# A change to a kernel

A Trainium2 kernel in raw Bass for eight cores. Each change is traced through the code before it is run; then its result is given, and at the end why.

## The inputs

The reference program's inputs, by name, type and shape, before any split over the cores:

~~~text
L0_attn_u: float32 [8, 512, 128]
L0_attn_W_in: float32 [772, 128]
L0_attn_conv_w: float32 [512, 1, 4]
L0_attn_conv_b: float32 [512]
L0_attn_W_rxbc: float32 [512, 256]
L0_attn_W_rdt: float32 [4, 256]
L0_attn_dt_bias: float32 [4]
L0_attn_A_log: float32 [4]
L0_attn_D_param: float32 [4]
L0_attn_norm_w: float32 [256]
L0_attn_W_out: float32 [128, 256]
L0_ffn_centroids: float32 [8, 128]
L0_ffn_ln_g: float32 [8, 128]
L0_ffn_ln_b: float32 [8, 128]
L0_ffn_w1: float32 [8, 512, 128]
L0_ffn_b1: float32 [8, 512]
L0_ffn_w2: float32 [8, 128, 512]
L0_ffn_b2: float32 [8, 128]
L1_attn_Wq: float32 [128, 128]
L1_attn_Wk: float32 [128, 128]
L1_attn_Wv: float32 [128, 128]
L1_ffn_cn_w1: float32 [128, 128]
L1_ffn_cn_b1: float32 [128]
L1_ffn_cn_w2: float32 [128, 64]
L1_ffn_cn_b2: float32 [64]
L1_ffn_cn_w3: float32 [64, 32]
L1_ffn_cn_b3: float32 [32]
L1_ffn_cn_w4: float32 [32, 1]
L1_ffn_cn_b4: float32 [1]
L1_ffn_gc_w1: float32 [128, 64]
L1_ffn_gc_b1: float32 [64]
L1_ffn_gc_w2: float32 [64, 32]
L1_ffn_gc_b2: float32 [32]
L1_ffn_gc_w3: float32 [32, 1]
L1_ffn_gc_b3: float32 [1]
L1_ffn_adaptive_range: float32 [1]
L2_attn_W_kqv: float32 [384, 128]
L2_ffn_gate_w: float32 [16, 128]
L2_ffn_w_gate: float32 [16, 128, 64]
L2_ffn_w_up: float32 [16, 128, 64]
L2_ffn_w_down: float32 [16, 64, 128]
L2_ffn_sw_gate: float32 [128, 64]
L2_ffn_sw_up: float32 [128, 64]
L2_ffn_sw_down: float32 [64, 128]
L3_attn_q_w: float32 [128, 128]
L3_attn_q_b: float32 [128]
L3_attn_k_w: float32 [128, 128]
L3_attn_k_b: float32 [128]
L3_attn_v_w: float32 [128, 128]
L3_attn_v_b: float32 [128]
L3_attn_out_w: float32 [128, 128]
L3_attn_out_b: float32 [128]
L3_attn_rel_embed: float32 [40, 16]
L3_attn_gru_const: float32 [1, 16, 1, 1]
L3_attn_gru_w: float32 [8, 8]
L3_attn_gru_b: float32 [8]
L3_ffn_W_exp: float32 [128, 512]
L3_ffn_b_exp: float32 [512]
L3_ffn_up_weights: float32 [9, 256, 2, 2]
L3_ffn_up_bias: float32 [512]
L3_ffn_down_weights: float32 [9, 256, 2, 2]
L3_ffn_W_con: float32 [512, 128]
L3_ffn_b_con: float32 [128]
L3_ffn_down_bias: float32 [128]
~~~

## The kernel

This version passes the check below. Parts that the changes do not touch are left out, as marked.

~~~python
from contextlib import ExitStack, contextmanager
import numpy as np
import concourse.bass as bass
from concourse import mybir
F32 = mybir.dt.float32
ACT = mybir.ActivationFunctionType
ALU = mybir.AluOpType
AX = mybir.AxisListType
P = 128
CORES = 8
NT = 512
TOK = NT
CK = TOK // P
# ... lines 14 to 23 left out
def signals(nc, *names):
    with ExitStack() as ctx:
        own = {n: ctx.enter_context(nc.semaphore(n)) for n in names}
# ... lines 27 to 34 left out
HALVES = [slice(h * TOK // 2, (h + 1) * TOK // 2) for h in range(2)]
HALF = TOK // 2
NORM = ("x_out", "n_centred", "n_squared", "n_var", "n_ln", "n_rstd", "n_out")
def norm_on_tensor(pe, s, mem, x, banks, outs_per_half):
    ps = mem["ps"]
# ... lines 40 to 46 left out
def norm_on_scalar(act, s, mem, banks):
    ps, sq, rs = mem["ps"], mem["n_sq"], mem["n_rs"]
# ... lines 49 to 51 left out
    for h, cols in enumerate(HALVES):
# ... lines 53 to 55 left out
        act.activation(rs[:, cols], rs[:, cols], ACT.Exp, scale=-0.5).then_inc(s["n_rstd"], 1)
def norm_on_vector(dve, s, mem, dst, banks):
    for h, cols in enumerate(HALVES):
        dve.wait_ge(s["n_rstd"], h + 1)
        dve.tensor_tensor(dst[:, cols], mem["ps"][banks[h]][:, 0:HALF], mem["n_rs"][:, cols], ALU.mult).then_inc(s["n_out"], 1)
NE = 8
FT = 4
NHM = 4
# ... lines 64 to 71 left out
W_PARTS = 3
# ... lines 73 to 76 left out
def layer0(nc, mem, A, x1, xn, f, pb, bias_dram, prepared, later):
    with ExitStack() as ctx:
        def sb(name, shape, dt=F32):
            return ctx.enter_context(nc.sbuf_tensor("l0_" + name, shape, dt))
# ... lines 81 to 83 left out
        m = dict(
            w_r=sb("w_r", [P, W_PARTS, 2, 4 * P], BF16), w_rdt=sb("w_rdt", [P, 2, W_PARTS, NHM], BF16), Yb=sb("Yb", [P, 2, 1 + TOK], BF16), dtb=sb("dtb", [P, CK * NHM]), a_neg=sb("a_neg", [P, CK * NHM]),
# ... lines 86 to 88 left out
            GM=sb("GM", [P, CK, NHM, P]), lda_upto=sb("lda_upto", [P, CK, NHM, P]), dtx=sb("dtx", [P, CK, DI]), dtxe=sb("dtxe", [P, CK - 1, DI]),
            S=sb("S", [P, CK - 1, DI]), E=sb("E", [P, 2, TOK]), t1=sb("t1", [P, 2, TOK]), g=sb("g", [P, 2, TOK]), rs=sb("rs", [P, TOK]),
# ... lines 91 to 94 left out
        mix = mixture_memory(sb, pb[:, :, :].rearrange("p h c -> p (h c)"), mem, A, xn, gff)
        mix["coef_dram"] = nc.dram_tensor("moe_coef", (NE, TOK), F32, kind="Internal").ap()
        routed = prepared
        if True:
            with ExitStack() as setup:
                def own_sb(name, shape, dt=F32):
                    return setup.enter_context(nc.sbuf_tensor("l0_" + name, shape, dt))
# ... lines 102 to 106 left out
                w_raw = mix["cbc"][:, 0:2, :]
                wdt_raw = own_sb("wdt_raw", [P, 2, NHM])
                prepare = prepare_memory(lambda name, shape: setup.enter_context(nc.sbuf_tensor("l3_" + name, shape, F32)), m)
                setup_stage(nc, mem, A, x0, m, start, mix, f, prepare, bias_dram, prepared, w_in, w_dt, raw, conv_w, conv_b, vec, w_out, w_raw, wdt_raw)
            out = dict(worst=worst, flag=flag, w_out=w_out, x0=x0, x1=x1, xn=xn, gate=gff, scaled=mix["sq"])
            recurrence(nc, mem, [start] * START_SWEEPS + [m] * SWEEPS, out, mix, prepared["experts_loaded"], routed, later)
# ... lines 113 to 122 left out
def halved(t):
# ... lines 124 to 126 left out
    return half.rearrange(f"p ({' '.join(dims)}) -> p {' '.join(dims)}", **dict(zip(dims[:-1], t.shape[1:-1])))
def starting_weights(pool, m, start):
# ... lines 129 to 136 stand in the diff
    k, side = g // 2, g % 2
    return [(FT3 * g + b, k, side, b, k if side == UP else INNER - 1 - k) for b in range(FT3)]
def block_of(k, side, b):
    return FT3 * (2 * k + side) + b
def across(dve, s, done, step, coef, stage_coef, far, src, dst, width):
    for b in range(FT3):
        dve.tensor_scalar(dst[:, b, 0:width], src[:, b, 0:width], coef(0, stage_coef, b), None, ALU.mult).then_inc(s["scaled_across"], 1)
    for b in range(FT3):
        dve.wait_ge(s["scaled_across"], FT3 * step + b + 1)
        dve.scalar_tensor_tensor(dst[:, b, 0:width], src[:, b ^ far, 0:width], coef(1, stage_coef, b), dst[:, b, 0:width], ALU.mult, ALU.add).then_inc(s[done], 1)
def setup_stage(nc, mem, A, x0, m, start, w, f, memory, bias_dram, signal, w_in, w_dt, raw, conv_w, conv_b, vec, w_out, w_raw, wdt_raw):
    ps = mem["ps"]
    pin, zs, xn = m["pin"], m["zs"], w["xn"]
    aff, affx, ea, key, rank, coef_e = (w[n] for n in ("aff", "affx", "ea", "key", "rank", "coef"))
    up, down, tmp, swap, mats, coef, rel_embed, onehot, rows = (memory[k] for k in ("up", "down", "tmp", "swap", "mats", "coef", "rel_embed", "onehot", "rows"))
# ... lines 152 to 193 stand in the diff
            sp.dma_start(mem["centre"][:, :], A["centre"]).then_inc(s["centre_loaded"], 16)
            sp.dma_start(coef[:, :, :, :, :], A["l3_coef"]).then_inc(s["down_loaded"], 16)
            sp.dma_start(down[:, :, :], A["l3_down"]).then_inc(s["down_loaded"], 16)
            sp.dma_start(swap[:, :, :], A["swap"]).then_inc(s["swap_loaded"], 16)
            sp.dma_start(up[:, :, :], A["l3_up"]).then_inc(s["up_loaded"], 16)
            for dst, src in w["loads"][:MIX_FIRST]:
                sp.dma_start(dst, src).then_inc(signal["moe_loaded"], 16)
            for dst, src in ((w_in[:, :, :], A["w_in"]), (conv_w[:, :, :], A["conv_w"]), (conv_b[:, :], A["conv_b"])):
                sp.dma_start(dst, src).then_inc(s["in_loaded"], 16)
            sp.dma_start(mem["ident"][:, :], A["ident"]).then_inc(s["ident_loaded"], 16)
            for dst, src in ((vec[:, :], A["vec"]), (w_raw, A["w_r"]), (wdt_raw[:, :, :], A["w_rdt"]), (w_out[:, :, :], A["w_out"]), (w_dt[:, :], A["w_dt"]),
                             (m["dtb"][:, :], A["dt_bias"]), (m["a_neg"][:, :], A["A_log"]), (m["upto"][:, :], A["upto"]), (m["after"][:, :], A["after"])):
# ... lines 206 to 218 stand in the diff
            sp.dma_start(bias_dram, rows[:, :]).then_inc(signal["bias_stored"], 16)
            sp.wait_ge(signal["bias_stored"], 16)
        LOADED = 16 * 9
        @block.gpsimd
        def _(pool):
# ... lines 224 to 227 left out
            for r in raw:
                pool.memset(r[:, 0:3], 0.0).then_inc(s["raw_zero"], 1)
# ... lines 230 to 237 stand in the diff
                pool.wait_ge(s["wdt"], 2 * part + 1)
                pool.tensor_copy(m["w_rdt"][:, :, part, :], wdt_raw[:, :, :]).then_inc(s["wdt"], 1)
# ... lines 240 to 251 stand in the diff
                if k >= 3:
                    pe.wait_ge(s["newest"], k - 2)
                pe.matmul(ps[IN_BANK[k]][:, :], w_in[:, k, :], xn[:, :], start=True, stop=True).then_inc(s["projected"], 1)
            def bias_row(c):
# ... lines 256 to 258 left out
                else:
                    pe.wait_ge(s["row_done"], c)
                pe.matmul(ps[ROW_BANK][0:NH, :], rel_embed[:, :], onehot[:, c * 512:(c + 1) * 512], start=True, stop=True).then_inc(s["row_mm"], 1)
# ... lines 262 to 264 left out
            norm_on_tensor(pe, s, mem, x0, NORM_BANKS, 0)
            pe.wait_ge(s["up_loaded"], 16)
# ... lines 267 to 303 stand in the diff
            last.then_inc(s["dt_mm"], 1)
            mix(pe, 7)
            bias_row(1)
            for g in range(8, GROUPS_OF_BLOCKS):
                mix(pe, g)
        @block.scalar
        def _(act):
            def projected(k):
                act.wait_ge(s["projected"], k + 1)
                act.activation(raw[k][:, 3:], ps[IN_BANK[k]][:, :], ACT.Copy).then_inc(s["moved_in"], 1)
                act.activation(pin[:, k, :], ps[IN_BANK[k]][:, :], ACT.Identity, scale=conv_w[:, k, 3:4], bias=conv_b[:, k:k + 1]).then_inc(s["newest"], 1)
            def row_moved(c):
                act.wait_ge(s["row_mm"], c + 1)
                act.activation(rows[:, c * 512:(c + 1) * 512], ps[ROW_BANK][0:NH, :], ACT.Copy).then_inc(s["row_done"], 1)
            act.preload_act_table_set("natural_log_exp_and_others")
            act.wait_ge(s["set"], 2)
# ... lines 320 to 327 stand in the diff
            act.activation(ea[:, :, :], aff[:, :, :], ACT.Exp, scale=-1.0).then_inc(s["ea_done"], 1)
# ... lines 329 to 335 stand in the diff
            act.activation(w["rstd"], w["rstd"], ACT.Exp, scale=-0.5).then_inc(s["ln_rs"], 1)
            act.wait_ge(s["pick_mm"], 1)
# ... lines 338 to 359 stand in the diff
                act.activation(zs[:, j, :], ps[IN_BANK[4 + j]][:, :], ACT.Silu).then_inc(s["z_done"], 1)
            act.preload_act_table_set("natural_log_exp_and_others")
        @block.vector
        def _(dve):
# ... lines 364 to 374 left out
            def down_coef(which, st, b):
                return coef[:, DOWN, OWN if which == 0 else INTO, st, b:b + 1]
            dve.wait_ge(s["down_loaded"], 32)
            across(dve, s, "across", 0, down_coef, NST - 1, 1 << (NST - 1 - INNER), down, tmp, P)
            dve.wait_ge(s["across"], FT3)
# ... lines 380 to 384 left out
            dve.tensor_tensor(w["xh"], xn[:, :], ps[MEAN_BANK][:, :], ALU.subtract).then_inc(s["ln_c"], 1)
            dve.wait_ge(s["aff_mm"], 1)
            dve.tensor_copy(aff[:, :, :], ps[SMALL_BANK][:, 0:CK * NE].rearrange("p (t e) -> p t e", t=CK)).then_inc(s["a1"], 1)
            dve.wait_ge(s["a1"], 1)
            dve.tensor_reduce(affx[:, :], aff[:, :, :], AX.X, ALU.max).then_inc(s["mx"], 1)
            dve.wait_ge(s["mx"], 1)
            dve.tensor_tensor(key[:, :, :], aff[:, :, :], affx[:, :, None].to_broadcast([P, CK, NE]), ALU.is_equal).then_inc(s["eq"], 1)
            dve.wait_ge(signal["moe_loaded"], 16 * MIX_FIRST)
# ... lines 393 to 397 left out
            dve.tensor_tensor(key[:, :, :], key[:, :, :], affx[:, :, None].to_broadcast([P, CK, NE]), ALU.is_equal).then_inc(s["oh"], 1)
# ... lines 399 to 410 left out
            dve.wait_ge(s["ln_c"], 1)
            dve.wait_ge(s["ln_rs"], 1)
            dve.tensor_tensor(w["xh"], w["xh"], w["rstd"], ALU.mult).then_inc(s["xh_done"], 1)
# ... lines 414 to 416 left out
            for h in range(2):
                dve.tensor_scalar(w_raw[:, h, :], w_raw[:, h, :], vec[:, 2 + h:3 + h], None, ALU.mult).then_inc(s["scaled"], 1)
# ... lines 419 to 430 left out
def hidden_input(act, w, e):
    t = w["h"][:, e, :] if e < FT else w["tmp"][e % 2]
    return act.activation(t, w["xh"], ACT.Identity, scale=w["ln_g"][:, e:e + 1], bias=w["ln_b"][:, e:e + 1])
def mixture_memory(sb, lent, mem, A, xn, gff):
    w = dict(xn=xn, gff=gff)
    at = 0
    for name, shape in (("w1", (NE, FT * P)), ("w2", (NE, FT, P)), ("cbc", (NE, TOK)), ("h", (FT, TOK))):
# ... lines 438 to 441 left out
    w.update(
        xe=sb("xe", [P, NE, TOK]), xh=mem["ln_xc"][:, :, :].rearrange("p k t -> p (k t)"),
        sq=mem["ln_sq"][:, :, :].rearrange("p k t -> p (k t)"), rstd=mem["ln_rs"][:, :, :].rearrange("p k t -> p (k t)"),
        cent=sb("cent", [P, NE]), ln_g=sb("ln_g", [P, NE]), ln_b=sb("ln_b", [P, NE]), b1=sb("b1", [NE, FT * P]), b2=sb("b2", [P, NE]),
        rank=sb("rank", [P, CK, NE]), aff=sb("aff", [P, CK, NE]), affx=sb("affx", [P, CK]), ea=sb("ea", [P, CK, NE]), key=sb("key", [P, CK, NE]),
        coef=sb("coef", [P, CK, NE]), coefT=sb("coefT", [NE, TOK]), pickT=sb("pickT", [NE, TOK]))
    w["tmp"] = (w["sq"], w["rstd"])
    w["loads"] = [(w["cent"][:, :], A["cent"]), (w["rank"][:, :, :], A["rank"]), (w["ln_g"][:, :], A["ln_g"]), (w["ln_b"][:, :], A["ln_b"]),
                  (w["b1"][:, :], A["b1"]), (w["b2"][:, :], A["b2"]), (w["w1"][:, :, :], A["w1"]), (w["w2"][:, :, :, :], A["w2"])]
    return w
MIX_FIRST = 4
# ... lines 453 to 461 stand in the diff
def finished(done):
    return [n for n in range(FT) if UPS * (n + 1) - 1 in done], [e for e in range(NE) if ALL_UPS + FT * (e + 1) - 1 in done]
def weighable(k):
    return range(max(0, units(k, "head").stop - ALL_UPS) // FT) if k in FILL else range(NE)
def newly_weighable(k):
    return weighable(k)[len(weighable(k - 1)) if k else 0:]
PER_SWEEP = dict(dt_mm=1, pre_mm=4, dt_sum=1, dt_pre=1, pre_done=4, dtr_done=1, act_done=4, g_mm=1, bT_mm=1, bT_done=1, xT_mm=1, dt_w_done=4,
                 dt_abs_done=1, dt_exp=1, dt_log=1, dt_done=1, lda_done=1, small_mm=1, small_moved=1, small_done=1, upto_done=4,
                 rep_done=1, d_mm=4, decay_done=4, Gm_done=1, GM_done=4, dtx_done=4, dt_end_done=1, dtxe_done=3, e_mm=2, E_done=2, st_mm=3, s_mul=2,
# ... lines 471 to 477 stand in the diff
    ps = mem["ps"]
    LAST = len(sweeps) - 1
    from_zero = w is not None
    def is_low(k):
        return "low" in sweeps[k]
# ... lines 483 to 501 left out
    def per_head(a, c):
        return a[:, c * NHM:(c + 1) * NHM][:, :, None].to_broadcast([P, NHM, HF])
# ... lines 504 to 507 left out
    with stage(nc, *PER_SWEEP, *(MIXED if w else ()), *(ENDING if out else ())) as (block, s):
        def need(engine, name, k, i):
            engine.wait_ge(s[name], count(name, k, i))
        if w is not None:
# ... lines 512 to 518 stand in the diff
        @block.tensor
        def _(pe):
            def unit(n):
                if n < ALL_UPS:
                    f, e = n // UPS, n % UPS
                    bank = ps[UP_BANKS[f % 2]]
# ... lines 525 to 531 stand in the diff
                else:
                    e, f = (n - ALL_UPS) // FT, (n - ALL_UPS) % FT
                    if f == 0 and e >= 2:
                        pe.wait_ge(s["weighted"], e - 1)
                    pe.wait_ge(s["h_done"], FT if e or f == FT - 1 else max(f + 1, FT - 1 + e % 2))
                    last = pe.matmul(ps[UP_BANKS[e % 2]][:, :], w["w2"][:, e, f, :], w["h"][:, f, :], start=(f == 0), stop=(f == FT - 1))
                    if f == FT - 1:
                        last.then_inc(s["down_mm"], 1)
            def fill(k, place):
                if w is not None:
                    for n in units(k, place):
                        unit(n)
            def sweep(k, m):
                w_r, w_rdt, Yb, av, lda, lda_upto, bT, dtx, dtxe, S, GM = (m[n] for n in (
                    "w_r", "w_rdt", "Yb", "act", "lda", "lda_upto", "bT", "dtx", "dtxe", "S", "GM"))
                fed = k or not from_zero
# ... lines 548 to 552 left out
                def feed_back(q):
                    if k:
                        need(pe, "fed_back", k - 1, q + 1)
                    for n, p in enumerate(PRE):
                        for h in range(2):
                            for part in range(parts):
                                last = pe.matmul(ps[n][:, HALVES[q]], w_r[:, part, h, p * P:(p + 1) * P], Yb[:, h, HALVES[q]],
                                                 start=(h == 0 and part == 0), stop=(h == 1 and part == parts - 1), skip_group_check=True)
                        if q:
# ... lines 562 to 567 stand in the diff
                        for h in range(2):
# ... lines 569 to 571 left out
                if w is not None and k == 0:
                    pe.wait_ge(loaded, 16 * (len(w["loads"]) - MIX_FIRST))
                fill(k, "head")
                need(pe, "lda_done", k, 1)
                pe.matmul(small_bank[:, 0:HN], m["after"][:, :], lda[:, :], start=True, stop=True)
                pe.matmul(small_bank[:, HN:2 * HN], m["ones"][:, :], lda[:, :], start=True, stop=True).then_inc(s["small_mm"], 1)
                def log_decays(c):
                    need(pe, "upto_done", k, c + 1)
                    if c >= 2:
                        need(pe, "decay_done", k, c - 1)
                    elif fed:
# ... lines 583 to 590 stand in the diff
                    last = turn(ps[4][:, chunk(c)], av[:, B_T, chunk(c)])
                last.then_inc(s["bT_mm"], 1)
                need(pe, "act_done", k, 2)
# ... lines 594 to 599 stand in the diff
                    need(pe, "act_done", k, 3 + j)
# ... lines 601 to 606 stand in the diff
                def chunk_state(c):
# ... lines 608 to 639 left out
                def mean_square(q):
                    need(pe, "sq_done", k, q + 1)
                    need(pe, "s_done", k, q + 2)
                    for j in range(2):
                        last = pe.matmul(ps[4 + q][:, 0:HALF], m["ones"][:, :], m["t1"][:, j, HALVES[q]], start=(j == 0), stop=(j == 1))
                    last.then_inc(s["ms_mm"], 1)
                own_chunks(0)
                past_chunks(0)
# ... lines 648 to 656 stand in the diff
            if True:
                g = sweeps[LAST]["g"]
# ... lines 659 to 664 left out
                pe.transpose(ps[1][0:1, 0:P], out["worst"][:, :], mem["ident"][:, :]).then_inc(s["worst_mm"], 1)
# ... lines 666 to 674 stand in the diff
                cols = HALVES[j]
                pool.tensor_tensor(sweeps[k]["Y"][:, :, cols], sweeps[k]["Y"][:, :, cols], sweeps[k]["Yb"][:, :, 1 + cols.start:1 + cols.stop], ALU.add).then_inc(s["y_kept"], 1)
            def add_expert(e):
                pool.wait_ge(s["weighted"], e + 1)
# ... lines 679 to 685 stand in the diff
                    pool.tensor_tensor(m["lda_upto"][:, c, :, :], m["upto"][:, None, :].to_broadcast([P, NHM, P]),
                                       m["lda"][:, c * NHM:(c + 1) * NHM][:, :, None].to_broadcast([P, NHM, P]), ALU.mult).then_inc(s["upto_done"], 1)
                pool.tensor_copy(m["lda_rep"][:, :, :], m["lda"][:, NHM:][:, :, None].to_broadcast([P, HN - NHM, HF])).then_inc(s["rep_done"], 1)
                if k and not is_low(k - 1):
# ... lines 690 to 704 stand in the diff
                if e < NE - 1:
# ... lines 706 to 709 left out
        def _(act):
            def hidden(f):
                act.wait_ge(s["up_mm"], f + 1)
                act.activation(w["h"][:, f, :], ps[UP_BANKS[f % 2]][:, :], ACT.Relu).then_inc(s["h_done"], 1)
            def filled(k, place):
                if w is not None:
                    for f in finished(units(k, place))[0]:
                        hidden(f)
# ... lines 718 to 723 stand in the diff
                need(act, "dt_w_done", k, 4)
                act.activation(dt_abs[:, :], dt_w[:, :], ACT.Abs).then_inc(s["dt_abs_done"], 1)
                need(act, "dt_abs_done", k, 1)
                act.activation(dt_abs[:, :], dt_abs[:, :], ACT.Exp, scale=-1.0).then_inc(s["dt_exp"], 1)
# ... lines 728 to 730 left out
                filled(k, "head")
                for n, p in enumerate(PRE):
                    if fed:
                        need(act, "pre_done", k, n + 1)
                    act.activation(av[:, p, :], (av if fed and is_low(k) else m["pin"])[:, p, :], ACT.Silu).then_inc(s["act_done"], 1)
# ... lines 736 to 738 left out
                for c in range(CK):
                    if c == 2:
                        need(act, "bT_mm", k, 1)
                        act.activation(m["bT"][:, :, :].rearrange("p c n -> p (c n)"), ps[4][:, 0:BT_COLS], ACT.Copy).then_inc(s["bT_done"], 1)
                    need(act, "d_mm", k, c + 1)
                    act.activation(m["decay"][:, c, :, :].rearrange("p h t -> p (h t)"), ps[D_BANK[c]][:, :], ACT.Exp).then_inc(s["decay_done"], 1)
                filled(k, "cross")
                for q in range(2):
                    need(act, "e_mm", k, q + 1)
                    act.activation(E[:, :, PAST[q]], past(q), ACT.Exp).then_inc(s["E_done"], 1)
# ... lines 749 to 758 stand in the diff
                        act.activation(m["Y"][:, j, :], m["Yb"][:, j, 1:], ACT.Copy).then_inc(s["y_kept"], 1)
                filled(k, "own")
# ... lines 761 to 771 stand in the diff
                if w is not None:
# ... lines 773 to 778 left out
                t1, Yb = sweeps[LAST]["t1"], sweeps[LAST]["Yb"]
                for q, cols in enumerate(HALVES):
                    act.wait_ge(s["diff"], q + 1)
                    act.activation(Yb[:, :, 1 + cols.start:1 + cols.stop], t1[:, :, cols], ACT.Copy).then_inc(s["fed_back"], 1)
        @block.vector
        def _(dve):
            def weigh(e):
                dve.wait_ge(s["down_mm"], e + 1)
                dve.wait_ge(routed["spread"], 16)
                if e >= 2:
                    dve.wait_ge(s["summed"], e - 1)
                dve.scalar_tensor_tensor(w["tmp"][e % 2], ps[UP_BANKS[e % 2]][:, :], w["b2"][:, e:e + 1], w["cbc"][:, e, :],
                                         ALU.add, ALU.mult).then_inc(s["weighted"], 1)
            def sweep(k, m):
                fed = k or not from_zero
# ... lines 794 to 858 left out
                def decay_times_BC(c):
                    need(dve, "decay_done", k, c + 1)
                    dve.tensor_tensor(GM[:, c, :, :], decay[:, c, :, :], Gm[:, c, :][:, None, :].to_broadcast([P, NHM, P]), ALU.mult).then_inc(s["GM_done"], 1)
# ... lines 862 to 879 left out
                def fed_back(q):
                    cols = HALVES[q]
                    after = slice(1 + cols.start, 1 + cols.stop)
                    scale = rs[:, cols][:, None, :].to_broadcast([P, 2, HALF])
                    need(dve, "rs_done", k, q + 1)
                    need(dve, "g_done", k, q + 1)
                    if low:
                        dve.tensor_tensor(m["Yb"][:, :, after], g[:, :, cols], scale, ALU.mult).then_inc(s["fed_back"], 1)
# ... lines 888 to 929 left out
                    dve.tensor_tensor(out["scaled"][:, cols], ps[0][:, cols], out["gate"][:, cols], ALU.mult).then_inc(s["scaled"], 1)
# ... lines 931 to 944 left out
def layout_l0(i, A):
    A["x0"] = i["L0_attn_u"].transpose(0, 2, 1)
    order = [3, 2, 0, 1]
    W = i["L0_attn_W_in"]
# ... lines 949 to 971 left out
def layer1(nc, mem, x, xn, xb, W, f, stacks, all_loaded, bias_loads, lent_load):
    with ExitStack() as ctx:
        def sb(name, shape, dt=F32):
            return ctx.enter_context(nc.sbuf_tensor("l1_" + name, shape, dt))
# ... lines 976 to 984 left out
def attend_and_couple(nc, mem, x, xn, xb, W, f, t, stacks, all_loaded, bias_loads, lent_load):
    ps = mem["ps"]
# ... lines 987 to 999 left out
    with stage(nc, *NORM, "scaled_across", "across", "up_turned", "up_done", "up_read", "gm_done", "half_done", "arc_done", "base_done", "gc_mm", "gc_act", "mm", "acted", "twisted", "fixed_done", "tw_done", "read",
# ... lines 1001 to 1012 left out
        def _(pe):
            def layer(c, l, chunks=range(PIECES)):
                for k in chunks:
# ... lines 1016 to 1022 left out
                    src = xn[:, HALVES[k]] if l == 0 else hid[0:rows[l - 1], k, :]
# ... lines 1024 to 1200 left out
                    dve.tensor_tensor(g[:, k - 1, :], g[:, k - 1, :], ps[tile_bank[k - 1]][:, 0:P], ALU.mult).then_inc(s["scaled"], 1)
# ... lines 1202 to 1244 left out
def cut_part(act, s, t, side, part, copy=ACT.Copy):
# ... lines 1246 to 1253 left out
def parts_in_dram(nc, name):
    return (nc.dram_tensor(name + "_q", (PARTS, HD, NH, NT), mybir.dt.bfloat16, kind="Internal").ap(),
            nc.dram_tensor(name + "_k", (HD, PARTS, NH, NT), mybir.dt.bfloat16, kind="Internal").ap())
# ... lines 1257 to 1290 left out
SCORE_BANKS, TURN_BANKS, OUT_BANK = (0, 1, 2, 6), (3, 4, 7), 5
RING_TILES = 7
NBUF, NTURN, LEAD = len(SCORE_BANKS), len(TURN_BANKS), len(SCORE_BANKS) - 1
# ... lines 1294 to 1312 left out
def copy_out(engine, n, s, mem, t, causal):
# ... lines 1314 to 1318 left out
    src = mem["ps"][TURN_BANKS[n % NTURN]][:, 0:k].rearrange("p (j q) -> p j q", q=P)
    dst = t["PT"][:, m % 2, c, 0:k // P, :]
# ... lines 1321 to 1324 left out
def heads_on_tensor(pe, s, mem, t, stacks, signal, causal, last_bank_free=None):
    ps, vm, PT, sc = mem["ps"], t["vm"], t["PT"], t["sc"]
# ... lines 1327 to 1370 left out
        last = pe.transpose(mem["ps"][3][0:NH, i * P:(i + 1) * P], t["rinv"][:, i, :], mem["ident"][:, :])
# ... lines 1372 to 1434 left out
            dve.tensor_tensor_reduce(sc[:, n % RING_TILES, 0:k], mem["ps"][SCORE_BANKS[n % NBUF]][:, 0:k], b, 1.0, 3e38, ALU.add, ALU.min,
                                     nmax[:, n:n + 1]).then_inc(s["sc_done"], 1)
# ... lines 1437 to 1444 left out
    return dict(sc=sc, gb=gb, f32=sc[:, 0:2, :], vb=sc[:, 2, :].rearrange("p (j e) -> p j e", j=TILES), rb=gb[:, 0, :], rT=gb[0:NH, 1, :],
                parts=sb("parts", [P, 2, PARTS, NT], mybir.dt.bfloat16), vm=sb("vm", [P, GROUPS, TILES, P]), PT=sb("PT", [P, 2, GROUPS, TILES, P]),
                nmax=sb("nmax", [P, NH * TILES]), rsum=sb("rsum", [P, TILES, NH]), rinv=sb("rinv", [P, TILES, NH]))
def layer2(nc, mem, x, xn, xa, W, stacks, lent_loaded):
    ps = mem["ps"]
    NE, TOPK, NPAIR = 16, 8, 8
    with ExitStack() as ctx:
        def sb(name, shape, dt=F32):
            return ctx.enter_context(nc.sbuf_tensor("l2_" + name, shape, dt))
# ... lines 1454 to 1456 left out
        wq, wk, wv, spread, gate_w, wg, wu, wd = (W[k] for k in (
# ... lines 1458 to 1475 left out
        with stage(
# ... lines 1477 to 1499 left out
            def _(pe):
                def up(e):
# ... lines 1502 to 1508 left out
                def down(e):
# ... lines 1510 to 1665 left out
                    dve.tensor_tensor(sq[:, CHUNKS[k]], sq[:, CHUNKS[k]], sat[:, CHUNKS[k]], ALU.mult).then_inc(s["scaled"], 1)
# ... lines 1667 to 1691 left out
FT3 = H3 // P
NST = 9
INNER = 7
# ... lines 1695 to 1698 left out
    return dict(w_up=sb("w_up", [P, H3]), w_down=sb("w_down", [P, FT3, P]), hbias=sb("hbias", [P, FT3]))
def prepare_memory(sb, lent):
# ... lines 1701 to 1705 left out
    up, down, tmp = view("g", FT3, P + 1), view("rs", FT3, P), view("S", FT3, P + 1)
    swap = view("act", INNER, P)
    mats = lent["GM"]
# ... lines 1709 to 1712 left out
    return dict(up=up, down=down, tmp=tmp, swap=swap, mats=mats, coef=coef, rel_embed=rel_embed, onehot=onehot, rows=rows)
# ... lines 1714 to 1721 left out
def layer3(nc, mem, x, xn, W, stacks, f, pb, prepared, out):
    ps = mem["ps"]
    with ExitStack() as ctx:
        def sb(name, shape, dt=F32):
            return ctx.enter_context(nc.sbuf_tensor("l3_" + name, shape, dt))
        sat, fout = sb("sat", [P, TOK]), sb("fout", [P, TOK])
        wq, wk, wv, wo, bvec, gw, gb, gconst, flip, spread = (W[k] for k in (
# ... lines 1729 to 1740 left out
        with stage(
# ... lines 1742 to 1760 left out
            def _(pe):
                def up(i):
# ... lines 1763 to 1874 left out
                    dve.tensor_tensor(sat[:, CHUNKS[k]], sat[:, CHUNKS[k]], fout[:, CHUNKS[k]], ALU.mult).then_inc(s["scaled"], 1)
                    dve.wait_ge(s["scaled"], NCHK + k + 1)
                    dve.tensor_tensor(x[:, CHUNKS[k]], x[:, CHUNKS[k]], sat[:, CHUNKS[k]], ALU.add).then_inc(s["x_out"], 1)
def layout_l3(i, A):
# ... lines 1879 to 1897 left out
    up = np.concatenate([i["L3_ffn_W_exp"].T, i["L3_ffn_b_exp"][:, None]], axis=1)
# ... lines 1899 to 1902 left out
    j, st = np.arange(H3)[None, :], np.arange(NST)[:, None]
    side = (j >> st) & 1
# ... lines 1905 to 1915 left out
def shared_memory(nc, ctx, A):
    def sb(name, shape, dt=F32):
        return ctx.enter_context(nc.sbuf_tensor(name, shape, dt))
    mem = dict(
        ps=[ctx.enter_context(nc.psum_tensor(f"bank{i}", [P, 512], F32)) for i in range(8)],
# ... lines 1921 to 1928 left out
def program(nc, A, out):
    with ExitStack() as ctx:
# ... lines 1931 to 1936 left out
        W = {n: ctx.enter_context(nc.sbuf_tensor("w_" + n, list(A[n].shape), F32)) for n in LATER}
        later = [(W[n][tuple(slice(None) for _ in A[n].shape)], A[n], prepared["weights_loaded"]) for n in LATER if n != LENT]
        f["up_inner"] = W[LENT][:, :, :].rearrange("p a b -> p (a b)")[:, 0:FT3 * (P + 1)].rearrange("p (a b) -> p a b", a=FT3)
        pb = ctx.enter_context(nc.sbuf_tensor("l3_position_bias", [P, NH, PBW], F32))
# ... lines 1941 to 1970 left out
~~~

## The check

Each version is built for the chip and then run in the instruction-level simulator with its race detector on. The run must end, and the outputs must be finite and agree with the reference within bounds. A version can fail by a data race, a semaphore race, a deadlock, NaN or inf, wrong values, a read of memory that it has not written, or a refusal by the build. The simulator fills memory that was never written with NaN and refuses most reads of bytes that still belong to an earlier tile. The race detector takes semaphore waits and drains, with what follows from them, as order. Queue order serves between TensorE's matmuls and transposes, except in the row-tile case below; on another engine it does not order a compute instruction's write after an earlier compute instruction's read, whatever the distance. It also counts as data races, when nothing orders them, two engines on one PSUM bank and 32-partition quadrant, reads included; two matmuls from different row tiles of one tiling mode into one bank and quadrant; and two Pool instructions in which different Q7 cores both read or both write the same 16 partitions, the cores being counted from each operand's start partition. A wait on an engine's compute instruction covers its earlier compute instructions. Most reads of SBUF or PSUM bytes last written under another tensor's name are refused, padding included.

## Change 1, to the kernel above

~~~diff
--- before.py
+++ after.py
@@ -129,8 +129,8 @@
     for k in START_WEIGHTS[1:]:
         whole = tuple(slice(None) for _ in m[k].shape)
         pool.tensor_copy(start[k][whole], m[k][whole])
-ROUTED = ("pick_done", "pick_stored", "pick_spread", "ct_done", "stored", "spread", "t_ready")
-BUTTERFLY_BANKS = (5, 6, 7)
+ROUTED = ("rest", "xe_done", "pick_done", "pick_stored", "pick_spread", "ct_done", "stored", "spread", "t_ready")
+BUTTERFLY_BANKS = ((6, 7), (4, 5))
 OWN, FROM, INTO = 0, 1, 2
 UP, DOWN = 0, 1
 def butterfly_blocks(g):
@@ -152,42 +152,42 @@
     GROUPS_OF_BLOCKS = 2 * INNER
     NORM_BANKS = (0, 1, 2, 3)
     IN_BANK = (0, 1, 2, 0, 1, 2)
-    MEAN_BANK, SMALL_BANK, ROW_BANK = 4, 3, 0
+    MEAN_BANK, SMALL_BANK, ROW_BANK = 3, 3, 0
     def width(side):
         return P + 1 if side == UP else P
     with stage(nc, *NORM, "x_loaded", "centre_loaded", "ident_loaded", "down_loaded", "swap_loaded", "up_loaded", "rows_loaded", "in_loaded", "mixer_loaded", "set",
-               "crossed_up", "crossed_down", "mixed", "moved", "across", "scaled_across", "row_mm", "row_done",
+               "crossed_up", "crossed_down", "mixed", "moved", "across", "scaled_across", "row_mm", "row_done", "r_parts",
                "raw_zero", "expd", "scaled", "projected", "dt_mm", "moved_in", "newest", "conv", "ln_mm", "ln_c", "ln_sq", "ln_ln", "ln_rs", "xh_done",
                "aff_mm", "a1", "ea_done", "a2", "mx", "eq", "k2", "oh", "coef_done", "pick_mm", "ct_mm", "wdt", "z_done") as (block, s):
         crossed = ("crossed_up", "crossed_down")
-        def make_mats(engine, g):
+        def mixed_at(side, b):
+            return ps[BUTTERFLY_BANKS[side][b // 2]][:, (b % 2) * (P + 1):(b % 2) * (P + 1) + width(side)]
+        def make_mats(engine, g, by_act):
             for n, k, side, b, st in butterfly_blocks(g):
                 if k >= 2:
                     engine.wait_ge(s["mixed"], block_of(k - 2, side, b) + 1)
                 scale = coef[:, side, INTO if side == UP else FROM, st, b:b + 1]
                 dst = mats[:, 2 * (k % 2) + side, b, :]
-                if side == UP:
-                    engine.activation(dst, swap[:, st, :], ACT.Copy, scale=scale).then_inc(s["crossed_up"], 1)
+                if by_act:
+                    engine.activation(dst, swap[:, st, :], ACT.Copy, scale=scale).then_inc(s[crossed[side]], 1)
                 else:
-                    engine.tensor_tensor(dst, swap[:, st, :], scale.to_broadcast([P, P]), ALU.mult).then_inc(s["crossed_down"], 1)
+                    engine.tensor_tensor(dst, swap[:, st, :], scale.to_broadcast([P, P]), ALU.mult).then_inc(s[crossed[side]], 1)
         def mix(pe, g):
             for n, k, side, b, st in butterfly_blocks(g):
                 pe.wait_ge(s[crossed[side]], FT3 * k + b + 1)
-                if n >= len(BUTTERFLY_BANKS):
-                    pe.wait_ge(s["moved"], n - len(BUTTERFLY_BANKS) + 1)
                 if k:
-                    pe.wait_ge(s["moved"], block_of(k - 1, side, b) + 1)
+                    pe.wait_ge(s["moved"], block_of(k - 1, side, b | 1) + 1)
                 elif side == DOWN:
                     pe.wait_ge(s["across"], 2 * FT3)
-                pe.matmul(ps[BUTTERFLY_BANKS[n % 3]][:, 0:width(side)], mats[:, 2 * (k % 2) + side, b, :], (up if side == UP else down)[:, b, 0:width(side)],
+                pe.matmul(mixed_at(side, b), mats[:, 2 * (k % 2) + side, b, :], (up if side == UP else down)[:, b, 0:width(side)],
                           start=True, stop=True).then_inc(s["mixed"], 1)
         def move(dve, g):
             for n, k, side, b, st in butterfly_blocks(g):
                 state = up if side == UP else down
                 new = state if k < INNER - 1 else f["up_inner"] if side == UP else f["w_down"]
-                dve.wait_ge(s["mixed"], n + 1)
+                dve.wait_ge(s["mixed"], block_of(k, side, b | 1) + 1)
                 dve.scalar_tensor_tensor(new[:, b, 0:width(side)], state[:, b, 0:width(side)], coef[:, side, OWN, st, b:b + 1],
-                                         ps[BUTTERFLY_BANKS[n % 3]][:, 0:width(side)], ALU.mult, ALU.add).then_inc(s["moved"], 1)
+                                         mixed_at(side, b), ALU.mult, ALU.add).then_inc(s["moved"], 1)
         @block.sync
         def _(sp):
             sp.dma_start(x0[:, :], A["x0"]).then_inc(s["x_loaded"], 16)
@@ -206,13 +206,15 @@
                 sp.dma_start(dst, src).then_inc(s["mixer_loaded"], 16)
             sp.dma_start(rel_embed[:, :], A["rel_embed"]).then_inc(s["rows_loaded"], 16)
             sp.dma_start(onehot[:, :], A["bucket_onehot"]).then_inc(s["rows_loaded"], 16)
-            for dst, src in w["loads"][MIX_FIRST:]:
+            for dst, src in w["loads"][MIX_FIRST:-1]:
                 sp.dma_start(dst, src).then_inc(signal["experts_loaded"], 16)
             pick_dram = nc.dram_tensor("moe_pick", (NE, TOK), F32, kind="Internal").ap()
             sp.wait_ge(signal["pick_done"], 1)
             sp.dma_start(pick_dram, w["pickT"][:, :]).then_inc(signal["pick_stored"], 16)
             sp.wait_ge(signal["pick_stored"], 16)
             sp.dma_start(w["xe"][:, :, :], pick_dram.partition_broadcast(P)).then_inc(signal["pick_spread"], 16)
+            for dst, src in w["loads"][-1:]:
+                sp.dma_start(dst, src).then_inc(signal["experts_loaded"], 16)
             sp.wait_ge(signal["ct_done"], 1)
             sp.dma_start(w["coef_dram"], w["coefT"][:, :]).then_inc(signal["stored"], 16)
             sp.wait_ge(s["row_done"], 2)
@@ -230,8 +232,8 @@
             pool.memset(m["Yb"][:, :, 0:1], 0.0)
             pool.wait_ge(s["down_loaded"], 32)
             pool.wait_ge(s["swap_loaded"], 16)
-            make_mats(pool, 1)
-            make_mats(pool, 3)
+            make_mats(pool, 1, False)
+            make_mats(pool, 3, False)
             pool.wait_ge(s["mixer_loaded"], LOADED)
             pool.tensor_tensor(wdt_raw[:, :, :], wdt_raw[:, :, :], vec[:, 2:4][:, :, None].to_broadcast([P, 2, NHM]), ALU.mult).then_inc(s["wdt"], 1)
             for part in range(W_PARTS):
@@ -240,12 +242,18 @@
                 if part < W_PARTS - 1:
                     pool.wait_ge(s["wdt"], 2 * part + 2)
                     pool.tensor_tensor(wdt_raw[:, :, :], wdt_raw[:, :, :], m["w_rdt"][:, :, part, :], ALU.subtract).then_inc(s["wdt"], 1)
-            make_mats(pool, 5)
-            for g in range(7, GROUPS_OF_BLOCKS, 2):
-                make_mats(pool, g)
+            make_mats(pool, 5, False)
+            pool.wait_ge(s["r_parts"], 1)
+            pool.tensor_tensor(w_raw, w_raw, m["w_r"][:, 0, :, :], ALU.subtract).then_inc(s["r_parts"], 1)
             pool.wait_ge(s["ident_loaded"], 16)
             pool.wait_ge(s["set"], 3)
             starting_weights(pool, m, start)
+            pool.wait_ge(s["r_parts"], 3)
+            pool.tensor_tensor(m["w_r"][:, 2, :, :], w_raw, m["w_r"][:, 1, :, :], ALU.subtract).then_inc(signal["rest"], 1)
+            pool.wait_ge(signal["pick_spread"], 16)
+            for e in range(FT):
+                pool.wait_ge(signal["t_ready"], e + 1)
+                pool.tensor_tensor(w["xe"][:, e, :], w["xe"][:, e, :], w["h"][:, e, :], ALU.mult).then_inc(signal["xe_done"], 1)
         @block.tensor
         def _(pe):
             def project(k):
@@ -267,37 +275,40 @@
             mix(pe, 0)
             pe.wait_ge(s["n_out"], 2)
             pe.matmul(ps[MEAN_BANK][:, :], mem["ones_mean"][:, :], xn[:, :], start=True, stop=True).then_inc(s["ln_mm"], 1)
+            mix(pe, 1)
             pe.wait_ge(signal["moe_loaded"], 16 * MIX_FIRST)
+            pe.wait_ge(s["ln_c"], 1)
             for t in range(CK):
                 last = pe.matmul(ps[SMALL_BANK][:, t * NE:(t + 1) * NE], xn[:, t * P:(t + 1) * P], w["cent"][:, :], start=True, stop=True)
             last.then_inc(s["aff_mm"], 1)
-            mix(pe, 1)
             pe.wait_ge(s["in_loaded"], 48)
             project(0)
             project(1)
             mix(pe, 2)
             pe.wait_ge(s["ln_sq"], 1)
+            pe.wait_ge(s["a1"], 1)
             pe.matmul(ps[MEAN_BANK][:, :], mem["ones_mean"][:, :], w["sq"], start=True, stop=True).then_inc(s["ln_mm"], 1)
+            project(2)
+            mix(pe, 3)
             pe.wait_ge(s["oh"], 1)
+            pe.wait_ge(s["ln_ln"], 1)
             pe.wait_ge(s["ident_loaded"], 16)
             for t in range(CK):
                 last = pe.transpose(ps[SMALL_BANK][0:NE, t * P:(t + 1) * P], key[:, t, :], mem["ident"][:, :])
             last.then_inc(s["pick_mm"], 1)
-            project(2)
-            mix(pe, 3)
             project(3)
             mix(pe, 4)
             project(4)
             mix(pe, 5)
             project(5)
             pe.wait_ge(s["coef_done"], 1)
-            pe.wait_ge(s["ln_ln"], 1)
+            pe.wait_ge(signal["pick_done"], 1)
             for t in range(CK):
                 last = pe.transpose(ps[MEAN_BANK][0:NE, t * P:(t + 1) * P], coef_e[:, t, :], mem["ident"][:, :])
             last.then_inc(s["ct_mm"], 1)
             bias_row(0)
             mix(pe, 6)
-            pe.wait_ge(signal["pick_done"], 1)
+            pe.wait_ge(signal["ct_done"], 1)
             pe.wait_ge(s["mixer_loaded"], LOADED)
             for c in range(CK):
                 last = pe.matmul(ps[SMALL_BANK][:, c * NHM:(c + 1) * NHM], xn[:, c * P:(c + 1) * P], w_dt[:, :], start=True, stop=True)
@@ -320,8 +331,8 @@
             norm_on_scalar(act, s, mem, NORM_BANKS)
             act.wait_ge(s["down_loaded"], 32)
             act.wait_ge(s["swap_loaded"], 16)
-            make_mats(act, 0)
-            make_mats(act, 2)
+            make_mats(act, 0, True)
+            make_mats(act, 2, True)
             act.wait_ge(s["ln_c"], 1)
             act.activation(w["sq"], w["xh"], ACT.Square).then_inc(s["ln_sq"], 1)
             act.wait_ge(s["a1"], 1)
@@ -329,7 +340,7 @@
             act.wait_ge(s["in_loaded"], 48)
             projected(0)
             projected(1)
-            make_mats(act, 4)
+            make_mats(act, 4, True)
             act.wait_ge(s["ln_mm"], 2)
             act.activation(w["rstd"], ps[MEAN_BANK][:, :], ACT.Ln, bias=mem["eps"][:, 0:1]).then_inc(s["ln_ln"], 1)
             act.wait_ge(s["ln_ln"], 1)
@@ -338,22 +349,27 @@
             act.activation(w["pickT"][:, :], ps[SMALL_BANK][0:NE, :], ACT.Copy).then_inc(signal["pick_done"], 1)
             projected(2)
             projected(3)
-            make_mats(act, 6)
+            make_mats(act, 6, True)
+            make_mats(act, 7, True)
+            act.wait_ge(s["scaled"], 2)
+            for h in range(2):
+                last = act.activation(m["w_r"][:, 0, h, :], w_raw[:, h, :], ACT.Copy)
+            last.then_inc(s["r_parts"], 1)
+            act.wait_ge(s["xh_done"], 1)
+            for e in range(FT):
+                hidden_input(act, w, e).then_inc(signal["t_ready"], 1)
             act.wait_ge(s["mixer_loaded"], LOADED)
             act.activation(m["a_neg"][:, :], m["a_neg"][:, :], ACT.Exp).then_inc(s["expd"], 1)
             act.wait_ge(s["ct_mm"], 1)
             act.activation(w["coefT"][:, :], ps[MEAN_BANK][0:NE, :], ACT.Copy).then_inc(signal["ct_done"], 1)
             row_moved(0)
-            make_mats(act, 8)
+            make_mats(act, 8, True)
+            make_mats(act, 9, True)
             row_moved(1)
-            act.wait_ge(s["scaled"], 2)
-            for h in range(2):
-                act.activation(m["w_r"][:, 0, h, :], w_raw[:, h, :], ACT.Copy)
-            make_mats(act, 10)
-            act.wait_ge(s["xh_done"], 1)
-            for e in range(FT):
-                hidden_input(act, w, e).then_inc(signal["t_ready"], 1)
-            make_mats(act, 12)
+            act.wait_ge(s["r_parts"], 2)
+            act.activation(m["w_r"][:, 1, :, :], w_raw, ACT.Copy).then_inc(s["r_parts"], 1)
+            for g in range(10, GROUPS_OF_BLOCKS):
+                make_mats(act, g, True)
             act.preload_act_table_set("silu_and_others")
             for j in range(2):
                 act.wait_ge(s["projected"], 5 + j)
@@ -453,9 +469,10 @@
 UPS = NE + 1
 ALL_UPS = FT * UPS
 UNITS = ALL_UPS + NE * FT
-FILL = {0: dict(cross=1, own=4, tail=4, after=3), 1: dict(head=3, cross=2, own=3, tail=4, after=2), 2: dict(head=3, cross=2, own=1, tail=4, after=1),
-        3: dict(head=3, cross=1, own=1, tail=3), 4: dict(head=3, cross=1, own=1, tail=3), 5: dict(head=3, cross=1, own=1, tail=3), 6: dict(head=3, cross=1, tail=3)}
-PLACES = ("head", "cross", "own", "tail", "after")
+FILL = {0: dict(cross=4, own=5, tail=6), 1: dict(fed=1, head=3, cross=3, own=4, tail=3), 2: dict(fed=1, head=3, cross=2, own=3, tail=3),
+        3: dict(fed=1, head=2, cross=1, own=2, tail=2), 4: dict(fed=1, head=2, cross=1, own=1, tail=2), 5: dict(fed=1, head=2, own=1, tail=2),
+        6: dict(head=2, cross=1, own=1, tail=2)}
+PLACES = ("fed", "head", "cross", "own", "tail")
 def units(k, place):
     first = sum(FILL.get(i, {}).get(q, 0) for i in range(k + 1) for q in PLACES if i < k or PLACES.index(q) < PLACES.index(place))
     return range(first, first + FILL.get(k, {}).get(place, 0))
@@ -471,7 +488,7 @@
                  s_done=3, intra_mm=2, inter_mm=2, t_mul=2, skip_done=2, t_add=2, g_done=2, sq_done=2, ms_mm=2, ln_done=2, rs_done=2, y_done=2, fed_back=2, y_kept=2)
 EXACT = ("dt_sum", "y_done", "y_kept")
 FED_BACK = ("dt_mm", "pre_mm", "dt_pre", "pre_done")
-MIXED = ("rest", "mid", "xe_done", "up_mm", "h_done", "down_mm", "weighted", "summed")
+MIXED = ("up_mm", "h_done", "down_mm", "weighted", "summed")
 ENDING = ("diff", "worst_done", "worst_mm", "out_mm", "gated", "gate_done", "scaled", "flag_done", *NORM)
 NORM_BANKS = (2, 3, 4, 5)
 def recurrence(nc, mem, sweeps, out, w=None, loaded=None, routed=None, later=()):
@@ -512,7 +529,7 @@
             @block.sync
             def _(sp):
                 sp.wait_ge(routed["stored"], 16)
-                sp.wait_ge(s["rest"], 2)
+                sp.wait_ge(routed["rest"], 1)
                 sp.dma_start(w["cbc"][:, :, :], w["coef_dram"].partition_broadcast(P)).then_inc(routed["spread"], 16)
                 for dst, src, done in later:
                     sp.dma_start(dst, src).then_inc(done, 16)
@@ -525,7 +542,7 @@
                     if f >= 2 and e == 0:
                         pe.wait_ge(s["h_done"], f - 1)
                     if e < NE:
-                        pe.wait_ge(s["xe_done"], e + 1)
+                        pe.wait_ge(routed["xe_done"], e + 1)
                         pe.matmul(bank[:, :], w["w1"][:, e, f * P:(f + 1) * P], w["xe"][:, e, :], start=(e == 0), stop=False)
                     else:
                         pe.matmul(bank[:, :], w["b1"][:, f * P:(f + 1) * P], w["pickT"][:, :], start=False, stop=True).then_inc(s["up_mm"], 1)
@@ -562,6 +579,7 @@
                             last.then_inc(s["pre_mm"], 1)
                 if fed:
                     feed_back(0)
+                    fill(k, "fed")
                     if k:
                         need(pe, "fed_back", k - 1, 2)
                     for c in range(CK):
@@ -583,8 +601,6 @@
                         need(pe, "pre_done", k, c + 1)
                     pe.matmul(ps[D_BANK[c]][:, :], m["after"][:, :], lda_upto[:, c, :, :].rearrange("p h t -> p (h t)"),
                               start=True, stop=True).then_inc(s["d_mm"], 1)
-                log_decays(0)
-                log_decays(1)
                 need(pe, "act_done", k, 1)
                 need(pe, "small_moved", k, 1)
                 for c in range(CK - 1):
@@ -594,6 +610,7 @@
                 for c in range(CK):
                     last = pe.matmul(ps[5][:, chunk(c)], av[:, B_T, chunk(c)], av[:, C_T, chunk(c)], start=True, stop=True)
                 last.then_inc(s["g_mm"], 1)
+                log_decays(0)
                 if fed:
                     need(pe, "pre_done", k, 4)
                 for j in range(2):
@@ -601,6 +618,7 @@
                     for c in range(CK):
                         last = turn(xT_bank(c)[:, j * P:(j + 1) * P], av[:, X_T[j], chunk(c)])
                 last.then_inc(s["xT_mm"], 1)
+                log_decays(1)
                 log_decays(2)
                 log_decays(3)
                 fill(k, "cross")
@@ -648,9 +666,8 @@
                 fill(k, "own")
                 own_chunks(1)
                 past_chunks(1)
+                mean_square(0)
                 fill(k, "tail")
-                mean_square(0)
-                fill(k, "after")
                 mean_square(1)
             for k, m in enumerate(sweeps):
                 sweep(k, m)
@@ -666,9 +683,8 @@
         @block.gpsimd
         def _(pool):
             def picked_input(e):
-                t = w["h"][:, e, :] if e < FT else w["tmp"][e % 2]
                 pool.wait_ge(routed["t_ready"], e + 1)
-                pool.tensor_tensor(w["xe"][:, e, :], w["xe"][:, e, :], t, ALU.mult).then_inc(s["xe_done"], 1)
+                pool.tensor_tensor(w["xe"][:, e, :], w["xe"][:, e, :], w["tmp"][e % 2], ALU.mult).then_inc(routed["xe_done"], 1)
             def keep(k, j):
                 need(pool, "fed_back", k, j + 1)
                 need(pool, "y_kept", k, 0)
@@ -679,7 +695,6 @@
                 if e:
                     pool.wait_ge(s["summed"], e)
                 pool.tensor_tensor(w["gff"][:, :], (w["gff"] if e else w["xn"])[:, :], w["tmp"][e % 2], ALU.add).then_inc(s["summed"], 1)
-            w_raw, w_r = (w["cbc"][:, 0:2, :], sweeps[0]["w_r"]) if w is not None else (None, None)
             for k, m in enumerate(sweeps):
                 need(pool, "lda_done", k, 1)
                 for c in range(CK):
@@ -690,15 +705,8 @@
                     for j in range(2):
                         keep(k - 1, j)
                 if w is not None and k == 0:
-                    pool.wait_ge(routed["pick_spread"], 16)
-                    for e in range(FT):
-                        picked_input(e)
-                    pool.tensor_tensor(w_raw, w_raw, w_r[:, 0, :, :], ALU.subtract).then_inc(s["rest"], 1)
                     for e in range(FT, NE):
                         picked_input(e)
-                    pool.wait_ge(s["mid"], 1)
-                    pool.wait_ge(s["rest"], 1)
-                    pool.tensor_tensor(w_r[:, 2, :, :], w_raw, w_r[:, 1, :, :], ALU.subtract).then_inc(s["rest"], 1)
                 for e in newly_weighable(k) if w is not None else ():
                     add_expert(e)
             for e in newly_weighable(LAST + 1) if w is not None else ():
@@ -718,6 +726,7 @@
             def sweep(k, m):
                 fed = k or not from_zero
                 av, dt_w, dt_abs, small, E, t1, g, rs = (m[n] for n in ("act", "dt_w", "dt_abs", "small", "E", "t1", "g", "rs"))
+                filled(k, "fed")
                 if fed:
                     need(act, "dt_pre", k, 1)
                 act.activation(dt_abs[:, :], m["dtr" if fed and is_low(k) else "dt_raw"][:, :], ACT.Exp, scale=-1.0).then_inc(s["dtr_done"], 1)
@@ -749,10 +758,8 @@
                 if w is not None and k == 0:
                     for e in range(FT, FT + 2):
                         hidden_input(act, w, e).then_inc(routed["t_ready"], 1)
-                    act.wait_ge(s["rest"], 1)
-                    act.activation(sweeps[0]["w_r"][:, 1, :, :], w["cbc"][:, 0:2, :], ACT.Copy).then_inc(s["mid"], 1)
                     for e in range(FT + 2, NE):
-                        act.wait_ge(s["xe_done"], e - 1)
+                        act.wait_ge(routed["xe_done"], e - 1)
                         hidden_input(act, w, e).then_inc(routed["t_ready"], 1)
                 if w is not None and k == START_SWEEPS:
                     for j in range(2):
@@ -761,11 +768,11 @@
                 for q, cols in enumerate(HALVES):
                     need(act, "g_done", k, q + 1)
                     act.activation(t1[:, :, cols], g[:, :, cols], ACT.Square).then_inc(s["sq_done"], 1)
-                    filled(k, "after" if q else "tail")
                     need(act, "ms_mm", k, q + 1)
                     act.activation(rs[:, cols], ps[4 + q][:, 0:HALF], ACT.Ln, bias=mem["eps"][:, 0:1], scale=1.0 / DI).then_inc(s["ln_done"], 1)
                     need(act, "ln_done", k, q + 1)
                     act.activation(rs[:, cols], rs[:, cols], ACT.Exp, scale=-0.5).then_inc(s["rs_done"], 1)
+                filled(k, "tail")
             for k, m in enumerate(sweeps):
                 sweep(k, m)
             if True:
~~~

### Trace

1. The diff, hunk by hunk.
- `ROUTED` gains `rest` and `xe_done`; `BUTTERFLY_BANKS` becomes (6,7) for UP and (4,5) for DOWN.
- `MEAN_BANK` moves from 4 to 3, shared with `SMALL_BANK`. `r_parts` is new. `mixed_at` puts two blocks in a bank; `make_mats` takes `by_act`; the waits in `mix` and `move` use `b | 1`.
- SP: the `w2` load goes behind the pick spread.
- Pool in setup: groups 1, 3, 5 only, then residues of `w_raw`, then `xe` for experts 0 to 3.
- PE in setup: new order and waits for bank 3.
- ACT in setup: groups 0, 2, 4, 6 and 7 to 13, `w_r` parts 0 and 1, earlier `hidden_input`.
- `FILL` and `PLACES`: `fed` added, `after` removed. `MIXED` loses three names, and the spread waits for `routed["rest"]`.
- Recurrence: `log_decays(0)` and `(1)` move later, `mean_square(0)` precedes the tail, and Pool and ACT lose the moved work.

2. Butterfly banks. `NST = 9` stages of H3 indices (`(j >> st) & 1`) give H3 = 512, so `FT3` is 4. For b = 1, `mixed_at` covers columns 129 to 257 at most, inside 512. Can PE write a bank while DVE reads it? For k = 1, b = 0, UP, `mix` waits `moved >= block_of(0,0,1)+1 = 2`, so both reads of bank 6 are over. `move` for b = 0 waits `mixed >= 2`, so both writes are over. For b = 2 the values are 4 and 4 on bank 7. At k = 6, DOWN, b = 3 the `moved` value is 4*11+4 = 48. Nothing accumulates, so the bits that a second `start=True` clears do no harm. The bank pairs are sound.

3. Bank 3. PE writes the mean, then waits `ln_c` (the DVE read) before the affinities. It waits `a1` before the second mean, `ln_ln` before the pick transposes, `pick_done` before the coefficient transposes and `ct_done` before the dt matmuls. Each reader's semaphore stands before the next write, so the sharing closes.

4. `r_parts`. ACT raises it to 1 after both part 0 copies, the second carrying the increment. Pool waits 1, subtracts and makes it 2. ACT waits 2, writes part 1 and makes it 3. Pool waits 3 and writes part 2. Each increment follows the previous one, so two incrementing engines are ordered here. The DVE `scaled` work reaches Pool through ACT's `scaled >= 2`.

5. `crossed_down` also gets a second incrementing engine. Before, groups 1, 3, 5, 7, 9, 11 and 13 were all Pool's. Now Pool has `make_mats(pool, 1, False)`, `3` and `5`, and ACT has `make_mats(act, 7, True)`, `9` and the odd groups from 11. The increment is `.then_inc(s[crossed[side]], 1)`, so Pool supplies counts 1 to 12 and ACT is meant to supply 13 onward.
PE's `mix(pe, 5)` has k = 2 and waits `FT3 * k + b + 1`, that is 9, 10, 11, 12.

6. Is ACT's group 7 ordered after Pool's group 5? For group 7, k = 3, `make_mats` waits `mixed >= block_of(1, DOWN, b) + 1`, that is 13 to 16, which are increments of `mix(pe, 3)`. That mix needs `crossed_down` 5 to 8, Pool's groups 1 and 3 only. ACT's earlier waits include `ln_c`, `a1`, `ln_mm` 2, `pick_mm` 1, `projected` up to 4, and `mixed` for groups 4 and 6 (groups 0 and 2), and none of the others, on loads, `set`, the norm and `ln_ln`, brings group 5. PE's `project(3)` stands before `mix(pe, 4)` and `mix(pe, 5)`, so `projected >= 4` brings nothing of group 5. ACT's `scaled` and `r_parts` waits come after `make_mats(act, 7, True)`.

7. Could Pool be ahead through its own conditions? Before group 5, Pool does `pool.wait_ge(s["mixer_loaded"], LOADED)`, nine DMAs, then the `wdt` chain. ACT first waits on `mixer_loaded` further down, after `hidden_input`; PE waits on it only before the dt matmuls. Some DVE lines are left out, so a hidden DVE wait on the loads might order the loads. Even then it would not order Pool's group 5 instructions: `wdt` is Pool's own chain and the printed edges give ACT no increment of group 5.

8. The consequence, by count. With Pool still in the `wdt` work, `crossed_down` is 8. ACT's four group 7 blocks write `mats[:, 3, b, :]` and raise it to 12. PE's waits for 9 to 12 then pass, and `mix(pe, 5)` reads `mats[:, 1, b, :]`, slot 2*(2%2)+1, which holds group 1's matrices or is being written by Pool. Two different sets of increments can meet one wait, whichever finishes first in a given run. An ordered data access behind that wait can no longer be proved either.

9. Other places. `xe_done` is raised by Pool alone in both stages, 4 then 8; ACT's wait `e - 1` gives 5 before `tmp[0]` is rewritten for e = 6. `crossed_up` is ACT's alone. `experts_loaded` still totals 64.

10. `FILL` sums to 15+14+12+8+7+6+6 = 68, equal to 36 + 32. Up groups end at units 8, 17, 26, 35: sweep 0 own, sweep 1 head, sweep 1 tail, sweep 2 own. Unit 27 wants `h_done` 2, supplied at sweep 1's head; unit 39 wants 4, supplied by `filled(k, "own")` before ACT's final loop. Weighable experts grow 2, 4, 5, 7, 8 from sweep 3. Unit 44, sweep 3 cross, wants `weighted` 1; unit 56, sweep 5 fed, wants 4, which sweep 4 supplies. No stall shows; DVE's place for `weigh` is left out.

11. Late decays. ACT's decay loop stands after all four Silu operations. PE reaches `log_decays(0)` after `small_moved` and `g_mm`. `decay_times_BC` reads `Gm`, made from `g_mm`'s bank, so DVE does not need a decay earlier than that point. This closes on the printed lines.

12. Weighing. The printed lines leave one fault, and it does not depend on timing: `crossed_down` has increments from Pool (9 to 12) and ACT (13 to 16) with no order between them, under PE's waits for 9 to 12. The stale or concurrent read of `mats` slot 1 follows from it, so the semaphore finding ranks first and a data race second. The forecast is a failure by a semaphore race.

Verdict before the run: it fails with a semaphore race (chance of passing: 4 in 100).

### Result

The version failed with a semaphore race.

~~~text
SemaphoreRace: Activation (I-437) increments semaphore 133:crossed_down from 12 to 13 and is not ordered after PE (I-245)'s wait for it >= 9, which can be met by Pool (I-124) (incremented it to 9) and also by this update: on hardware the wait may pass after either.
~~~

## Trying a fix

Steps 5 to 8 found this fault. PE (I-245) waits for `crossed_down` >= 9, Pool (I-124) reaches 9 in group 5, and Activation (I-437) makes 12 into 13 in group 7. A repair can order ACT's increments after Pool's twelfth; one wait before group 7 also covers 9, 11 and 13.

~~~diff
--- before.py
+++ after.py
@@ -351,4 +351,5 @@
             projected(3)
             make_mats(act, 6, True)
+            act.wait_ge(s["crossed_down"], 3 * FT3)
             make_mats(act, 7, True)
             act.wait_ge(s["scaled"], 2)
~~~

ACT's increments from 13 on now follow all twelve of Pool's, so they follow every increment that PE's waits for 9 to 12 count. Pool's group 5 needs only the loads, its own `wdt` chain and `mixed` up to 8, none of which waits for ACT's group 7, so no cycle appears. The remaining risk is a hidden second fault in the moved work, such as `starting_weights` or the new bank order, where some lines are left out. Chance of passing: 80 in 100.

The patched version passed the check.

The run confirms that the added wait for 12 orders ACT's later increments and that no stall follows in the simulator; the patched version was not run on a chip. The patch cures the fault, because PE's waits for 9 to 12 can be met by Pool's increments alone. It gives up an overlap: ACT's group 7, and the `w_r` and `hidden_input` work queued behind it, now wait for Pool's group 5. No run tested the other hunks alone.

## Why change 1 failed

An increment that a wait did not count is safe when it is ordered after the wait, or after the increments that the wait counted. The message gives the first form, and the second is settled from the tools' source. Before the change Pool alone raised `crossed_down`, so one engine supplied the whole count in order.

The overview page of the Trainium skill says that the engines run in parallel and synchronise only through semaphores. On a chip PE could therefore pass early and read `mats` slot 1 with group 1's matrices; that was not run.

The trace in hindsight. The forecast was right, for the right cause. Step 5 decided it by finding two engines on `crossed_down`, and step 6 showed that ACT's group 7 needs only `mixed` 13 to 16, which rest on Pool's groups 1 and 3. The counts of step 9 hold. Step 7 allowed for left-out DVE lines, and step 10 left DVE's place for `weigh` open; the patched version's pass shows no stall there in the simulator. The data race that step 12 ranked second was not reported, and no run tested it separately.

To carry over. When part of a semaphore's producers moves to another engine, check that the new engine's first increment is ordered after every wait meant for the old engine's counts, or after the increments that those waits count.
